# Rescheduling of the first phase of a fused conditional-linear and ternary FFN kernel: order of DMA loads and transposes, GpSimd scaling and sums, ScalarE abs-sums and rounds, VectorE ternary pieces, and the PE weight-mean matmuls

A Trainium2 kernel in raw Bass, reviewed for correctness before it was run.

## The reference

~~~python
import numpy as np
import jax
import jax.numpy as jnp
def _softmax(x, axis=-1):
    return jax.nn.softmax(x, axis=axis)
def _gelu(x):
    return jax.nn.gelu(x, approximate=True)
def _silu(x):
    return jax.nn.silu(x)
def _sigmoid(x):
    return jax.nn.sigmoid(x)
def _layernorm(x, axis=-1, eps=1e-05):
    m = jnp.mean(x, axis=axis, keepdims=True)
    v = jnp.var(x, axis=axis, keepdims=True)
    return (x - m) / jnp.sqrt(v + eps)
def _scatter_add(tgt, idx, src, axis=0):
    return tgt.at[idx].add(src)
def _segment_sum(src, seg, n):
    return jax.ops.segment_sum(src, seg, n)
kernel_name = 'mk_adaln_ffn_d1_seqx_r2_b1612b'
def setup_inputs(seed: int=0):
    np.random.seed(seed)
    _w = jnp.asarray
    def _rec_inputs():
        import jax
        import jax.numpy as jnp
        _rk = jax.random.key(seed)
        x = 7.22e-05 + 1 * jax.random.normal(jax.random.fold_in(_rk, 1), (2, 2048, 512), jnp.float32)
        _lenS = 2048 - jax.random.randint(jax.random.fold_in(_rk, 7), (2,), 0, max(1, 2048 // 4) + 1, jnp.int32)
        _lenS2 = 2048 - jax.random.randint(jax.random.fold_in(_rk, 8), (2,), 0, max(1, 2048 // 4) + 1, jnp.int32)
        cond_8 = jax.random.uniform(jax.random.fold_in(_rk, 11), (2, 8), jnp.float32, 0.0, 0.999837)
        return (x, cond_8)
    x, cond_8 = _rec_inputs()
    def _L0_cond_setup():
        import jax, jax.numpy as jnp
        import numpy as np
        key = jax.random.key(seed)
        k1, k2, k3, k4, k5 = jax.random.split(key, 5)
        B, N, T, O, G = (32, 128, 512, 512, 8)
        x = jax.random.normal(k1, (B, N, T), dtype=jnp.float32)
        y = jax.random.uniform(k2, (B, G), dtype=jnp.float32)
        weight = jax.random.normal(k3, (G, O, T), dtype=jnp.float32) * (1.0 / np.sqrt(T))
        mask = jax.random.uniform(k4, (O, T), dtype=jnp.float32)
        bias = jax.random.normal(k5, (O,), dtype=jnp.float32)
        return {'x': x, 'y': y, 'weight': weight, 'mask': mask, 'bias': bias}
    _L0_cond_all = _L0_cond_setup()
    _L0_cond_in = {k: v for k, v in _L0_cond_all.items() if k in ('weight', 'mask', 'bias')}
    del _L0_cond_all
    def _L0_ffn_setup():
        import jax, jax.numpy as jnp
        import numpy as np
        HIDDEN = 512
        INNER = 2048
        def _weight_quant(w):
            scale = 1.0 / jnp.clip(jnp.mean(jnp.abs(w)), 1e-05)
            wq = jnp.clip(jnp.round(w * scale), -1.0, 1.0) / scale
            return w + jax.lax.stop_gradient(wq - w)
        def _act_quant(x):
            scale = 127.0 / jnp.clip(jnp.max(jnp.abs(x), axis=-1, keepdims=True), 1e-05)
            xq = jnp.clip(jnp.round(x * scale), -128.0, 127.0) / scale
            return x + jax.lax.stop_gradient(xq - x)
        def _bitlinear(x, w):
            return jnp.einsum('bsi,oi->bso', _act_quant(x), _weight_quant(w))
        key = jax.random.key(seed)
        k0, k1, k2, k3 = jax.random.split(key, 4)
        x = jax.random.normal(k0, (4, 1024, HIDDEN), dtype=jnp.float32)
        w_gate = jax.random.normal(k1, (INNER, HIDDEN), dtype=jnp.float32) / np.sqrt(HIDDEN)
        w_up = jax.random.normal(k2, (INNER, HIDDEN), dtype=jnp.float32) / np.sqrt(HIDDEN)
        w_down = jax.random.normal(k3, (HIDDEN, INNER), dtype=jnp.float32) / np.sqrt(INNER)
        return {'x': x, 'w_gate': w_gate, 'w_up': w_up, 'w_down': w_down}
    _L0_ffn_all = _L0_ffn_setup()
    _L0_ffn_in = {k: v for k, v in _L0_ffn_all.items() if k in ('w_gate', 'w_up', 'w_down')}
    del _L0_ffn_all
    return {'x': x, 'cond_8': cond_8, 'L0_cond_weight': _L0_cond_in['weight'], 'L0_cond_mask': _L0_cond_in['mask'], 'L0_cond_bias': _L0_cond_in['bias'], 'L0_ffn_w_gate': _L0_ffn_in['w_gate'], 'L0_ffn_w_up': _L0_ffn_in['w_up'], 'L0_ffn_w_down': _L0_ffn_in['w_down']}
def reference(x, cond_8, L0_cond_weight, L0_cond_mask, L0_cond_bias, L0_ffn_w_gate, L0_ffn_w_up, L0_ffn_w_down):
    import jax
    import jax.numpy as jnp
    def _L0_cond_ref(x, y, weight, mask, bias):
        import jax, jax.numpy as jnp
        import numpy as np
        masked_w = weight * mask[None, :, :]
        w_bot = jnp.einsum('bg,got->bot', y, masked_w)
        return jnp.einsum('bnt,bot->bno', x, w_bot) + bias
    def _L0_ffn_ref(x, w_gate, w_up, w_down):
        import jax, jax.numpy as jnp
        import numpy as np
        HIDDEN = 512
        INNER = 2048
        def _weight_quant(w):
            scale = 1.0 / jnp.clip(jnp.mean(jnp.abs(w)), 1e-05)
            wq = jnp.clip(jnp.round(w * scale), -1.0, 1.0) / scale
            return w + jax.lax.stop_gradient(wq - w)
        def _act_quant(x):
            scale = 127.0 / jnp.clip(jnp.max(jnp.abs(x), axis=-1, keepdims=True), 1e-05)
            xq = jnp.clip(jnp.round(x * scale), -128.0, 127.0) / scale
            return x + jax.lax.stop_gradient(xq - x)
        def _bitlinear(x, w):
            return jnp.einsum('bsi,oi->bso', _act_quant(x), _weight_quant(w))
        gate = jax.nn.silu(_bitlinear(x, w_gate))
        up = _bitlinear(x, w_up)
        return _bitlinear(gate * up, w_down)
    x = x + _L0_ffn_ref(_L0_cond_ref(x, cond_8, L0_cond_weight, L0_cond_mask, L0_cond_bias), L0_ffn_w_gate, L0_ffn_w_up, L0_ffn_w_down)
    return x
_drawn_inputs = setup_inputs
def setup_inputs(seed=0):
    import zlib
    import numpy as np
    out = dict(_drawn_inputs(seed))
    spreads = {}
    factors = {}
    for name, (base, spread) in spreads.items():
        noise = np.random.default_rng([zlib.crc32(name.encode()), seed]).standard_normal(out[name].shape)
        drawn = base * np.exp(spread * noise) if base else spread * noise
        out[name] = jnp.asarray(drawn.astype(out[name].dtype))
    for name, factor in factors.items():
        out[name] = (out[name] * factor).astype(out[name].dtype)
    return out
~~~

## The kernel before

This version passed the check below.

Parts that the change does not touch are left out, as marked.

~~~python
from contextlib import ExitStack
import concourse.bass as bass
from concourse import mybir
F32 = mybir.dt.float32
BF16 = mybir.dt.bfloat16
F16 = mybir.dt.float16
ALU = mybir.AluOpType
ACT = mybir.ActivationFunctionType
AX = mybir.AxisListType
P = 128
BATCH, SEQ, HID, INNER, G = 2, 2048, 512, 2048, 8
TILES = BATCH * SEQ // P
HALF = TILES // BATCH
KH = HID // P
CH = INNER // 512
KI = INNER // P
PIECES = 4
T16 = P // G
BLOCKS = P // T16
EARLY = 6
FIRST = 3
XSLOTS = 8
LATE = TILES - 2
HSLOTS = 3
QSLOTS = 4
PLAIN = 8
SEEDED = 16
PAIR0 = SEEDED // 2
PAIR_END = LATE // 2
COND_C = 6
SUM_TILE = 10
SUM_PAIR = {9: 1, 12: 2}
SUM_BANK = (6, 7, 7)
ROUND = 12582912.0
QMAX = 127.0
FLOOR = 1e-5
GATE, UP, MIX = 4, 0, 6
A, B, GA, GB, LAST = 2, 3, (4, 6), (5, 7), (6, 7, UP)
GFIRST = 3
GROUPS = HALF - GFIRST
GSTEP = 2 * GFIRST
LATE_SLICES = {(0, 1): (0, 0), (0, 3): (0, 1), (1, 0): (0, 2), (1, 1): (0, 3), (1, 3): (1, 0), (2, 0): (1, 1),
               (2, 1): (1, 2), (2, 2): (1, 3)}
PAIRS = HALF - 1
NB = HID // 2
def cond_bank(t):
    if PLAIN <= t < SEEDED:
        return (t - PLAIN) % 6
    return t % 8 if t < PLAIN or t >= LATE else 2 * ((t // 2 - 7) % 3) + t % 2
def tiles_read(t):
    return t + 1 if t < PLAIN else PLAIN + t - LATE + 1
def pair_banks(r):
    return cond_bank(2 * r), cond_bank(2 * r + 1)
KB = KI // 2
QBUF = 4
LOOP = range(2, 7)
def build(nc, xT, x, y_col, wcond, mask, bias, w_gate, w_up, w_down, out):
    with ExitStack() as ctx:
        def sb(name, shape, dt):
            return ctx.enter_context(nc.sbuf_tensor(name, shape, dt))
        def sem(name):
            return ctx.enter_context(nc.semaphore(name))
        tern_gate = sb("tern_gate", [P, CH, KH, 512], F16)
        tern_up = sb("tern_up", [P, CH, KH, 512], F16)
        tern_down = sb("tern_down", [P, KI, HID], F16)
        mask_sb = tern_down[:, :, :].rearrange("p a n -> p (a n)").bitcast(F32).rearrange("p (b k n) -> p b k n", b=BATCH, k=KH)
        w_bot = sb("w_bot", [P, BATCH, KH, HID], F32)
        qT = sb("qT", [P, TILES, KH, P], F16)
        xT_sb = sb("xT_sb", [P, XSLOTS, KH, P], F32)
        wc = sb("wc", [P, KH, BLOCKS, HID], F32)
        raw_a = wc[:, 0:2].rearrange("p k g n -> p (k g n)").rearrange("p (a n) -> p a n", a=PIECES)
        raw_b = wc[:, 2:4].rearrange("p k g n -> p (k g n)").rearrange("p (a n) -> p a n", a=PIECES)
        low = wc[:, 0:2].rearrange("p k g n -> p (k g n)")
        combo = low[:, 0:4096].bitcast(F16).rearrange("p (i k n) -> p i k n", i=4, k=KB)
# ... lines 75 to 99 left out
        ones = sb("ones", [P, P], F32)
        abs_sum = sb("abs_sum", [P, 3, PIECES], F32)
        w_mean = sb("w_mean", [P, 4], F32)
        w_inv = sb("w_inv", [P, 4], F32)
# ... lines 104 to 120 left out
        ps = ctx.enter_context(nc.psum_tensor("ps", [P, 8, 512], F32))
# ... lines 122 to 124 left out
        s_wc = [[sem(f"s_wc{k}_{i}") for i in range(4)] for k in range(KH)]
        s_raw = [[sem(f"s_raw{m}_{a}") for a in range(PIECES)] for m in range(3)]
        s_xT = [sem(f"s_xT{i}") for i in range(XSLOTS)]
        s_qT = [sem(f"s_qT{i}") for i in range(QSLOTS)]
# ... lines 129 to 146 left out
        clipped = sem("clipped")
        tern_done = sem("tern_done")
        cond_psum = sem("cond_psum")
        h_ready = sem("h_ready")
# ... lines 151 to 203 left out
        abs_out = [tern_gate[:, :].rearrange("p c k n -> p c (k n)").bitcast(BF16),
                   tern_up[:, :].rearrange("p c k n -> p c (k n)").bitcast(BF16),
                   tern_down[:, :].rearrange("p (a k) n -> p a (k n)", a=PIECES).bitcast(BF16)]
        terns = [tern_gate[:, :].rearrange("p c k n -> p c (k n)"), tern_up[:, :].rearrange("p c k n -> p c (k n)"),
                 tern_down[:, :].rearrange("p (a k) n -> p a (k n)", a=PIECES)]
        def pair_shared(r):
            return cond_shared_sb[:, r % 2]
        block = ctx.enter_context(nc.Block())
        @block.sync
        def _(sp):
            def load_xT(t):
                if t >= XSLOTS:
                    sp.wait_ge(cond_psum, t - XSLOTS + 1)
                sp.dma_start(xT_sb[:, t % XSLOTS], xT[t]).then_inc(s_xT[t % XSLOTS], 16)
            def load_mask(b, k):
                sp.dma_start(mask_sb[:, b, k], mask[b, :, k]).then_inc(s_mask[b][k], 16)
            def load_wc(k):
                for i in range(4 if k > 0 else 0):
                    sp.dma_start(wc[:, k, 2 * i:2 * i + 2], wcond[k, :, 2 * i:2 * i + 2]).then_inc(s_wc[k][i], 16)
                load_mask(0, k)
            def load_raw(m, src, a):
                sp.dma_start(raws[m][:, a], src[a]).then_inc(s_raw[m][a], 16)
            def transpose_q(t):
                sp.wait_ge(q_ready, t + 1)
                sp.dma_start_transpose(qT[:, t], q_sb[:, t % QSLOTS]).then_inc(s_qT[t % QSLOTS], 16)
            sp.dma_start(y_sb[:, :], y_col).then_inc(s_small, 16)
            load_wc(0)
            for t in range(FIRST):
                load_xT(t)
            load_wc(1)
            for t in range(FIRST, EARLY):
                load_xT(t)
            load_wc(2)
            load_wc(3)
            for t in range(EARLY, XSLOTS):
                load_xT(t)
            sp.dma_start(bias_sb[:, :], bias.partition_broadcast(P)).then_inc(s_bias, 16)
            for a in range(PIECES):
                if a % 2 == 0:
                    sp.wait_ge(mix_psum, 2 * (a // 2 + 1))
                load_raw(0, w_gate, a)
            for t in range(8, 12):
                load_xT(t)
            transpose_q(0)
            for k in range(KH):
                load_mask(1, k)
            transpose_q(1)
            sp.wait_ge(mix_psum, 2 * KH)
            load_raw(1, w_up, 0)
            load_raw(1, w_up, 1)
            transpose_q(2)
            load_xT(12)
            load_xT(13)
            transpose_q(3)
            load_raw(1, w_up, 2)
            load_raw(1, w_up, 3)
            load_xT(14)
            for t in range(4, 8):
                transpose_q(t)
                load_xT(11 + t)
            load_xT(19)
            for a in range(2):
                sp.wait_ge(tern_done, a + 1)
                load_raw(2, w_down, a)
            for r in range(PLAIN // 2, PAIR_END):
                for t in (2 * r, 2 * r + 1):
                    transpose_q(t)
                for t in (2 * r + 10, 2 * r + 11):
                    if PAIR0 <= r + 1 and t < TILES:
                        load_xT(t)
                if r < 6:
                    sp.wait_ge(tern_done, r - 1)
                    load_raw(2, w_down, r - 2)
                    load_xT(2 * r + 12)
                    load_xT(2 * r + 13)
            for t in range(2):
                sp.dma_start(x_res[:, t], x[t]).then_inc(s_xres[t], 16)
            def transpose_q2(t):
                if t >= QBUF:
                    sp.wait_ge(down_psum, 7 * ((t - QBUF) // 2 + 1))
                for half in range(2):
                    sp.wait_ge(q2_ready[half], t + 1)
                    sp.dma_start_transpose(q2T[:, t % QBUF, KB * half:KB * half + KB, :],
                                           q2[:, 1024 * half:1024 * half + 1024]).then_inc(s_q2T[half], 16)
            def store(t):
                par = t % 2
                sp.wait_ge(result_ready, t + 1)
                sp.dma_start(out[t], result[:, par]).then_inc(s_store[par], 16)
                if t + 2 < LATE:
                    sp.dma_start(x_res[:, par], x[t + 2]).then_inc(s_xres[par], 16)
            for s in range(1, TILES):
                if s % 2 == 1 and s >= 5:
                    store(s - 5)
                    if s == TILES - 1:
                        transpose_q2(s - 1)
                    store(s - 4)
                if s < TILES - 1:
                    transpose_q2(s - 1)
                if s in (2, 3):
                    transpose_q(LATE + s - 2)
                if s == 4:
                    for q in range(QSLOTS):
                        sp.wait_ge(s_qT[q], 16 * (TILES // QSLOTS))
                    for i in range(2):
                        sp.dma_start(x_tail[:, i], x[LATE + i]).then_inc(s_xtail, 16)
            transpose_q2(TILES - 1)
            for t in (LATE - 2, LATE - 1):
                store(t)
            sp.wait_ge(last_ready, 1)
            sp.dma_start(out[LATE], h_sb[:, 0]).then_inc(s_last, 16)
            for half in range(2):
                cut = slice(NB * half, NB * half + NB)
                sp.wait_ge(last_ready, 2 + half)
                sp.dma_start(out[LATE + 1][:, cut], h_sb[:, 1, cut]).then_inc(s_last, 16)
            for par in range(2):
                sp.wait_ge(s_store[par], 16 * PAIRS)
            sp.wait_ge(s_last, 48)
        @block.gpsimd
        def _(pool):
# ... lines 323 to 327 left out
            def combine_gate(q):
                b11, b12 = tern_gate[:, q, 0:2], tern_gate[:, q + 2, 0:2]
                b21, b22 = tern_gate[:, q, 2:4], tern_gate[:, q + 2, 2:4]
                combos, done = gcombo[q], gcombo_ready[q]
                pool.wait_ge(tern_done, PIECES)
                pool.wait_ge(cond_psum, TILES if q == 0 else LATE)
                nc.gpsimd.tensor_tensor(combos[:, 0], b12, b11, ALU.subtract).then_inc(done, 1)
# ... lines 335 to 341 left out
                b21, b22 = w_bot[:, 1, 2:4, 0:NB], w_bot[:, 1, 2:4, NB:HID]
                pool.wait_ge(w_bot1_ready, KH)
                nc.gpsimd.tensor_tensor(cond_t[:, 0], b12, b11, ALU.subtract).then_inc(cond_t_ready, 1)
                nc.gpsimd.tensor_tensor(cond_t[:, 2], b22, b12, ALU.subtract).then_inc(cond_t_ready, 1)
                pool.wait_ge(cond_t_ready, 1)
                nc.gpsimd.tensor_tensor(cond_t[:, 1], b22, cond_t[:, 0], ALU.subtract).then_inc(cond_t_ready, 1)
                pool.wait_ge(cond_t_ready, 3)
                nc.gpsimd.tensor_tensor(cond_t[:, 3], b21, cond_t[:, 1], ALU.subtract).then_inc(cond_t_ready, 1)
            def apply_mask(k):
                pool.wait_ge(half_merged, 2 * k + 2)
                pool.wait_ge(s_mask[1][k], 16)
                nc.gpsimd.tensor_tensor(w_bot[:, 1, k], w_bot[:, 1, k], mask_sb[:, 1, k], ALU.mult).then_inc(w_bot1_ready, 1)
            def scale_piece(m, a):
                pool.wait_ge(mean_step, 3 * (m + 1))
                nc.gpsimd.tensor_scalar(raws[m][:, a], raws[m][:, a], w_inv[:, m:m + 1], ROUND, ALU.mult, ALU.add
                                        ).then_inc(scaled, 1)
            def pair_sum(r, i):
                s0, s1, n, sums = 2 * r % XSLOTS, 2 * r % XSLOTS + 1, r - PAIR0, x_sum[r % 2]
                a11, a12, a21, a22 = xT_sb[:, s0, 0:2], xT_sb[:, s0, 2:4], xT_sb[:, s1, 0:2], xT_sb[:, s1, 2:4]
                if i == 0:
                    for slot in (s0, s1):
                        pool.wait_ge(s_xT[slot], 16 * (2 * r // XSLOTS + 1))
                if n >= 2:
                    freed, count = ((cond_shared, n - 1), (cond_u2, n - 1), (cond_u3, n - 1), (cond_psum, 2 * r - 2))[i]
                    pool.wait_ge(freed, count)
                if i in (1, 3):
                    pool.wait_ge(x_sum_ready, 4 * n + (0, 1, 0, 2)[i])
                in0, in1, op = ((a21, a22, ALU.add), (sums[:, 0], a11, ALU.subtract), (a11, a21, ALU.subtract),
                                (a12, sums[:, 1], ALU.subtract))[i]
                nc.gpsimd.tensor_tensor(sums[:, i], in0, in1, op).then_inc(x_sum_ready, 1)
            def first_sums(r):
                pair_sum(r, 0)
                pair_sum(r, 1)
            def last_sums(r):
                pair_sum(r, 2)
                pair_sum(r, 3)
            scale_piece(0, 0)
            for k in range(KH):
                apply_mask(k)
            for a in range(1, PIECES):
                scale_piece(0, a)
            combine_cond()
            first_sums(8)
            last_sums(8)
            first_sums(9)
            scale_piece(1, 0)
            last_sums(9)
            scale_piece(1, 1)
            first_sums(10)
            scale_piece(1, 2)
            last_sums(10)
            scale_piece(1, 3)
            for r in range(11, 14):
                first_sums(r)
                last_sums(r)
            scale_piece(2, 0)
            first_sums(14)
            scale_piece(2, 1)
            last_sums(14)
            scale_piece(2, 2)
            scale_piece(2, 3)
            b11, b12 = tern_down[:, 0:KB, 0:NB], tern_down[:, 0:KB, NB:HID]
            b21, b22 = tern_down[:, KB:KI, 0:NB], tern_down[:, KB:KI, NB:HID]
            pool.wait_ge(tern_done, 3 * PIECES)
            nc.gpsimd.tensor_tensor(combo[:, 0], b12, b11, ALU.subtract).then_inc(combo_ready, 1)
            nc.gpsimd.tensor_tensor(combo[:, 2], b22, b12, ALU.subtract).then_inc(combo_ready, 1)
            def unit_of(t):
                pool.wait_ge(p_col, 3 * t + 1)
                nc.gpsimd.tensor_scalar(out_unit[:, t:t + 1], p_max[:, t % 2:t % 2 + 1], up_step[:, t:t + 1], w_mean[:, 2:3],
                                        ALU.mult, ALU.mult).then_inc(unit_done, 1)
            def finish_first(j):
                pool.wait_ge(c11_out, j + 1)
                pool.wait_ge(c12_out, j + 1)
                pool.wait_ge(s_xres[0], 16 * j + 16)
                nc.gpsimd.tensor_tensor(result[:, 0], result[:, 0], x_res[:, 0], ALU.add).then_inc(result_ready, 1)
            def scale_c22(j):
                pool.wait_ge(c22_done, j + 1)
                nc.gpsimd.tensor_scalar(result[:, 1, NB:HID], result[:, 1, NB:HID], out_unit[:, 2 * j + 1:2 * j + 2], 1.0,
                                        ALU.mult, ALU.mult).then_inc(c22_scaled, 1)
            def finish_second(j):
                pool.wait_ge(c21_out, j + 1)
                pool.wait_ge(c22_scaled, j + 1)
                pool.wait_ge(s_xres[1], 16 * j + 16)
                nc.gpsimd.tensor_tensor(result[:, 1], result[:, 1], x_res[:, 1], ALU.add).then_inc(result_ready, 1)
            def add_tiles(g, i):
                t0, t1, b = GSTEP + 2 * g, GSTEP + 2 * g + 1, g % 2
                a11, a12, a21, a22 = qT[:, t0, 0:2], qT[:, t0, 2:4], qT[:, t1, 0:2], qT[:, t1, 2:4]
                if i == 0:
                    if g == 0:
                        pool.wait_ge(cond_psum, TILES)
                        for q in range(QSLOTS):
# ... lines 433 to 468 left out
        def _(act):
            def abs_sum_piece(m, a):
                act.wait_ge(s_raw[m][a], 16)
                if m == 2 and a == 0:
# ... lines 473 to 488 left out
            def seed_tile(t):
# ... lines 490 to 494 left out
                nc.scalar.activation(ps[:, cond_bank(t)], bias_sb[:, :], ACT.Copy).then_inc(tile_seeded, 1)
            def seed_bias(r):
                act.wait_ge(h_rounded, 2 * r - 5)
                nc.scalar.activation(ps[:, pair_banks(r)[1], 0:NB], bias_sb[:, 0:NB], ACT.Copy).then_inc(cond_seeded, 1)
            def copy_first(r):
                b0, b1 = pair_banks(r)
                act.wait_ge(cond_first, r - PAIR0 + 1)
                act.wait_ge(h_rounded, 2 * r - 4)
                nc.scalar.activation(ps[:, b0, 0:NB], ps[:, b1, 0:NB], ACT.Copy).then_inc(cond_copied, 1)
            def pair_round(r, i):
# ... lines 505 to 507 left out
                nc.scalar.activation(h_sb[:, t % HSLOTS], ps[:, pair_banks(r)[i]], ACT.Copy, bias=ROUND, scale=h_inv[:, c:c + 1]
                                     ).then_inc(h_rounded, 1)
            def pair_convert(r):
                act.wait_ge(h_rounded, 2 * r + 2)
                cond_convert(2 * r)
# ... lines 513 to 629 left out
            def even_step(s):
# ... lines 631 to 636 left out
                    silu_chunk(s, 0)
                    silu_chunk(s, 1)
                if s > 0:
                    round_tile(s - 1, 1)
                if j is not None:
                    scale_c11(j)
                if g is not None:
                    convert(s - 2, 0, 1)
                    for q in range(2):
                        silu_block(g, q, 1)
                else:
                    silu_chunk(s, 2)
                if s == 0:
                    pair_round(PAIR_END - 1, 1)
                    pair_round(PAIR_END - 1, 0)
                    pair_convert(PAIR_END - 1)
                if s > 0:
                    convert(s - 1, 1, 0)
                if j is not None:
                    scale_c12(j)
                if s > 0:
                    convert(s - 1, 1, 1)
                if g is None:
                    silu_chunk(s, 3)
                if s == 2:
                    cond_round(LATE)
            for i in range(4):
                nc.scalar.dma_start(wc[:, 0, 2 * i:2 * i + 2], wcond[0, :, 2 * i:2 * i + 2]).then_inc(s_wc[0][i], 16)
            act.wait_ge(s_small, 16)
            nc.scalar.activation(warm[:, :], y_sb[:, 0:1], ACT.Silu)
            act.wait_ge(half_ready, 1)
            for k in range(KH):
                act.wait_ge(mix_psum, 2 * k + 1)
                for b in range(BATCH):
                    nc.scalar.activation(w_bot[:, b, k], ps[:, MIX], ACT.Copy, scale=half_on[:, b:b + 1]
                                         ).then_inc(half_copied, 1)
            def pair_tile(r):
                pair_round(r, 1)
                pair_round(r, 0)
                pair_convert(r)
            abs_sum_piece(0, 0)
            cond_round(0)
            seed_tile(8)
            seed_tile(9)
            abs_sum_piece(0, 1)
            cond_round(1)
            abs_sum_piece(0, 2)
            seed_tile(10)
            cond_round(2)
            abs_sum_piece(0, 3)
            cond_round(3)
            seed_tile(11)
            seed_tile(12)
            cond_round(4)
            cond_round(5)
            seed_tile(13)
            cond_round(6)
            abs_sum_piece(1, 0)
            cond_round(7)
            pair_tile(4)
            seed_tile(14)
            seed_tile(15)
            abs_sum_piece(1, 1)
            abs_sum_piece(1, 2)
            pair_tile(5)
            seed_bias(8)
            abs_sum_piece(1, 3)
            pair_tile(6)
            seed_bias(9)
            copy_first(8)
            for r in range(PAIR0 + 1, PAIR_END):
                copy_first(r)
                pair_round(r - 2, 1)
                if r + 1 < PAIR_END:
                    seed_bias(r + 1)
                pair_round(r - 2, 0)
                pair_convert(r - 2)
                if r in (9, 10, 11):
                    abs_sum_piece(2, r - 9)
                if r == 11:
                    abs_sum_piece(2, 3)
            pair_round(PAIR_END - 2, 1)
            pair_round(PAIR_END - 2, 0)
            pair_convert(PAIR_END - 2)
            for s in range(0, TILES, 2):
                even_step(s)
                odd_step(s + 1)
            scale_c11(PAIRS - 1)
            for half in range(2):
                convert(TILES - 1, 1, half)
            scale_c12(PAIRS - 1)
            scale_c21(PAIRS - 1)
        @block.vector
        def _(dve):
            def mix_weights():
                dve.wait_ge(ident_ready, 1)
                nc.vector.tensor_reduce(fold[:, :], ident[:, :].rearrange("p (g m) -> p m g", m=T16), AX.X, ALU.add
                                        ).then_inc(fold_ready, 1)
                nc.vector.tensor_reduce(half_on[:, :], ident[:, :].rearrange("p (c h m) -> p h c m", h=2, m=T16), AX.XY,
                                        ALU.add).then_inc(half_ready, 1)
                dve.wait_ge(s_small, 16)
                dve.wait_ge(fold_ready, 1)
                for i, b in enumerate((0, 1, 0)):
                    nc.vector.tensor_scalar(mix_w[:, T16 * i:T16 * i + T16], fold[:, :], y_sb[:, b:b + 1], None, ALU.mult
                                            ).then_inc(mix_w_ready, 1)
                dve.wait_ge(half_ready, 1)
            def merge_halves(k):
                for b in range(BATCH):
                    dve.wait_ge(mix_psum, 2 * k + 2)
                    dve.wait_ge(half_copied, 2 * k + b + 1)
                    nc.vector.scalar_tensor_tensor(out=w_bot[:, b, k], in0=ps[:, MIX + 1], scalar=half_on[:, 1 - b:2 - b],
                                                   in1=w_bot[:, b, k], op0=ALU.mult, op1=ALU.add).then_inc(half_merged, 1)
                    if b == 0:
                        apply_mask(k)
            def apply_mask(k):
                dve.wait_ge(half_merged, 2 * k + 1)
                dve.wait_ge(s_mask[0][k], 16)
                nc.vector.tensor_tensor(w_bot[:, 0, k], w_bot[:, 0, k], mask_sb[:, 0, k], ALU.mult).then_inc(w_bot0_ready, 1)
            def weight_mean(m):
                dve.wait_ge(abs_all_done, m + 1)
                nc.vector.tensor_reduce(w_mean[:, 3:4], ps[:, SUM_BANK[m], 0:PIECES], AX.X, ALU.add).then_inc(mean_step, 1)
                dve.wait_ge(mean_step, 3 * m + 1)
                nc.vector.tensor_scalar(w_mean[:, m:m + 1], w_mean[:, 3:4], 1.0 / (HID * INNER), FLOOR, ALU.mult, ALU.max
# ... lines 760 to 762 left out
            def ternary_piece(m, a):
                n = PIECES * m + a
                dve.wait_ge(scaled, n + 1)
                nc.vector.tensor_scalar(terns[m][:, a], raws[m][:, a], -ROUND, 1.0, ALU.add, ALU.min).then_inc(clipped, 1)
                dve.wait_ge(clipped, n + 1)
                nc.vector.tensor_scalar(terns[m][:, a], terns[m][:, a], -1.0, None, ALU.max).then_inc(tern_done, 1)
            def cond_tile(t):
                slot = t % HSLOTS
# ... lines 771 to 782 left out
            def bias_difference():
                dve.wait_ge(s_bias, 16)
                nc.vector.tensor_tensor(bias_diff[:, :], bias_sb[:, NB:HID], bias_sb[:, 0:NB], ALU.subtract
                                        ).then_inc(bias_diff_ready, 1)
            def pair_share(r):
                dve.wait_ge(bias_diff_ready, 1)
                dve.wait_ge(cond_shared, r - PAIR0 + 1)
                nc.vector.tensor_tensor(pair_shared(r), ps[:, COND_C, 0:NB], bias_diff[:, :], ALU.add
                                        ).then_inc(cond_shared_out, 1)
            def pair_seed(r):
                b0, b1 = pair_banks(r)
                dve.wait_ge(cond_u2, r - PAIR0 + 1)
                dve.wait_ge(cond_shared_out, r - PAIR0 + 1)
                nc.vector.tensor_tensor(ps[:, b0, NB:HID], ps[:, b1, 0:NB], pair_shared(r), ALU.add).then_inc(cond_summed, 1)
            def pair_c22(r):
                b1 = pair_banks(r)[1]
                dve.wait_ge(cond_u3, r - PAIR0 + 1)
                dve.wait_ge(cond_shared_out, r - PAIR0 + 1)
                nc.vector.tensor_tensor(ps[:, b1, NB:HID], ps[:, b1, 0:NB], pair_shared(r), ALU.add).then_inc(cond_c22, 1)
            def pair_largest(r):
                b0, c = pair_banks(r)[0], 4 + 2 * (r % 2)
                dve.wait_ge(cond_psum, 2 * r + 2)
# ... lines 805 to 918 left out
                if j is not None and par == 0:
                    add_blocks(j, 2, b0, b1)
                product(s, par, 2, g)
                if isinstance(s, int) and s == 0:
                    ternary_piece(2, 3)
                if isinstance(s, int) and s == 2:
                    combine_down(3, 2)
                largest(s, par, 0, 0, 3)
                product(s, par, 3, g)
                if j is not None and par == 0:
                    sum_c22(j)
                largest(s, par, 1, 3, 4)
                if not (isinstance(s, int) and s < 2):
                    dve.wait_ge(unit_done, s - 1)
                dve.wait_ge(part_ready, 2 * s + 2)
                nc.vector.tensor_scalar(p_max[:, par:par + 1], p_part[:, par, 0:1], p_part[:, par, 1:2], column(p_floor, s),
                                        ALU.max, ALU.max).then_inc(p_col, 1)
                dve.wait_ge(p_col, 3 * s + 1)
                nc.vector.reciprocal(p_inv[:, par:par + 1], p_max[:, par:par + 1]).then_inc(p_col, 1)
                dve.wait_ge(p_col, 3 * s + 2)
                nc.vector.tensor_scalar(p_scale[:, par:par + 1], p_inv[:, par:par + 1], QMAX, None, ALU.mult
                                        ).then_inc(p_col, 1)
            def round_last():
                dve.wait_ge(p_col, 3 * TILES)
                for half in range(2):
                    cut = prod[:, 1, 1024 * half:1024 * half + 1024]
                    nc.vector.tensor_scalar(cut, cut, p_scale[:, 1:2], ROUND, ALU.mult, ALU.add).then_inc(last_rounded, 1)
            mix_weights()
            for k in range(KH):
                merge_halves(k)
            dve.wait_ge(s_bias, 16)
            bias_difference()
            for t in range(PLAIN):
                cond_tile(t)
                if t == 6:
                    weight_mean(0)
            ternary_piece(0, 0)
            pair_largest(4)
            ternary_piece(0, 1)
            pair_largest(5)
            ternary_piece(0, 2)
            pair_largest(6)
            ternary_piece(0, 3)
            pair_share(8)
            for r in range(PAIR0 + 1, PAIR_END):
                pair_seed(r - 1)
                pair_largest(r - 2)
                pair_share(r)
                pair_c22(r - 1)
                if r == 9:
                    weight_mean(1)
                    units(0)
                if 10 <= r < 10 + PIECES:
                    ternary_piece(1, r - 10)
                if r == 12:
                    weight_mean(2)
                if r == 14:
                    ternary_piece(2, 0)
            pair_seed(PAIR_END - 1)
            pair_largest(PAIR_END - 2)
            pair_c22(PAIR_END - 1)
            ternary_piece(2, 1)
            pair_largest(PAIR_END - 1)
            step(0, 0)
            step(1, 1)
            step(2, 0, LATE)
            step(3, 1, LATE + 1, j=0, b0=0)
            units(1)
            dve.wait_ge(units_ready, 8)
            for s in range(4, 4 * LOOP[0]):
                step(s, s % 2, j=(s - 4 + s % 2) // 2, b0=(s - 4 + s % 2) % QBUF,
                     g=(s - GSTEP) // 2 if s >= GSTEP else None)
            with dve.Fori(LOOP[0], LOOP[-1] + 1, 1) as u:
                step(4 * u, 0, j=2 * u - 2, b0=0, g=2 * u - GFIRST)
                step(4 * u + 1, 1, j=2 * u - 1, b0=2, g=2 * u - GFIRST)
                step(4 * u + 2, 0, j=2 * u - 1, b0=2, g=2 * u + 1 - GFIRST)
                step(4 * u + 3, 1, j=2 * u, b0=0, g=2 * u + 1 - GFIRST)
            for s in range(4 * LOOP[-1] + 4, TILES):
                step(s, s % 2, j=(s - 4 + s % 2) // 2, b0=(s - 4 + s % 2) % QBUF, g=(s - GSTEP) // 2)
            round_last()
            sum_seed(PAIRS - 1)
            add_blocks(PAIRS - 1, 2, (LATE - 2) % QBUF, (LATE - 1) % QBUF)
            sum_c22(PAIRS - 1)
            finish_last(0)
            for c in range(2):
                finish_last(1, c)
        @block.tensor
        def _(pe):
            def cond_products(t, ks):
                seeded = PLAIN <= t < SEEDED
                for k in ks:
                    ins = nc.tensor.matmul(ps[:, cond_bank(t)], xT_sb[:, t % XSLOTS, k], w_bot[:, t // HALF, k],
# ... lines 1011 to 1135 left out
            early_products(KH - 1, range(FIRST, EARLY))
            def abs_total(m):
                if m == 0:
                    pe.wait_ge(ones_ready, 1)
                pe.wait_ge(h_ready, (7, 8, 8)[m])
                pe.wait_ge(abs_done, PIECES * (m + 1))
                if m == 2:
                    pe.wait_ge(mean_step, 4)
                nc.tensor.matmul(ps[:, SUM_BANK[m], 0:PIECES], ones[:, :], abs_sum[:, m], start=True, stop=True
                                 ).then_inc(abs_all_done, 1)
            def pair_product(r, i):
                b, n, (b0, b1) = 2 * r // HALF, r - PAIR0, pair_banks(r)
                s0, s1, sums, combos = 2 * r % XSLOTS, 2 * r % XSLOTS + 1, x_sum[r % 2], cond_t
                if i == 0:
# ... lines 1150 to 1170 left out
                w = w_bot[:, b]
                place = (ps[:, COND_C, 0:NB], ps[:, b1, 0:NB], ps[:, b0, 0:NB], ps[:, b1, 0:NB], ps[:, b1, 0:NB],
                         ps[:, b0, NB:HID], ps[:, b1, 0:NB])[i]
                for k in range(2):
                    tile, weight = ((sums[:, 0, k], combos[:, 0, k]), (xT_sb[:, s0, k], w[:, k, 0:NB]),
                                    (xT_sb[:, s0, 2 + k], w[:, 2 + k, 0:NB]), (sums[:, 1, k], combos[:, 1, k]),
                                    (sums[:, 2, k], combos[:, 2, k]), (sums[:, 3, k], w[:, 2 + k, NB:HID]),
                                    (xT_sb[:, s1, 2 + k], combos[:, 3, k]))[i]
                    ins = nc.tensor.matmul(place, tile, weight, start=(i == 0 and k == 0), stop=(k == 1),
                                           skip_group_check=(i > 0))
                if i == 0:
                    ins.then_inc(cond_shared, 1)
                if i == 1:
                    ins.then_inc(cond_first, 1)
                if i == 3:
                    ins.then_inc(cond_u2, 1)
                if i == 4:
                    ins.then_inc(cond_u3, 1)
                if i == 6:
                    ins.then_inc(cond_psum, 2)
            for t in range(EARLY, SEEDED):
                if t == SUM_TILE:
                    abs_total(0)
                pe.wait_ge(s_xT[t % XSLOTS], 16 * (t // XSLOTS + 1))
                if t == MIX:
                    pe.wait_ge(half_copied, 2 * KH)
                elif t == MIX + 1:
                    pe.wait_ge(half_merged, 2 * KH)
                else:
                    pe.wait_ge(tile_seeded, t - PLAIN + 1)
                cond_products(t, range(KH))
            for r in range(PAIR0, PAIR_END):
                if r == HALF // 2:
                    pe.wait_ge(w_bot1_ready, KH)
                pair_product(r, 1)
                pair_product(r, 0)
                if r in SUM_PAIR:
                    abs_total(SUM_PAIR[r])
                if r > PAIR0:
                    pair_product(r - 1, 4)
                    pair_product(r - 1, 5)
                pair_product(r, 2)
                pair_product(r, 3)
                if r > PAIR0:
                    pair_product(r - 1, 6)
            for s in range(3):
                if s < 2:
                    pe.wait_ge(s_qT[s], 16)
                else:
                    for q in range(QSLOTS):
                        pe.wait_ge(s_qT[q], 16 * ((LATE - 1 - q) // QSLOTS + 1))
                if s == 0:
                    pe.wait_ge(tern_done, PIECES)
                    pe.wait_ge(h_rounded, LATE - 4)
                    gate_chunk(0, 0)
                    pair_product(PAIR_END - 1, 4)
                    pair_product(PAIR_END - 1, 5)
                    gate_chunk(0, 1)
                    pair_product(PAIR_END - 1, 6)
                    pe.wait_ge(h_rounded, LATE - 2)
                for c in range(CH):
                    if s == 0:
                        pe.wait_ge(tern_done, PIECES + c + 1)
                    if s > 0 or c >= 2:
                        gate_chunk(s, c)
                    up_chunk(s, c)
                    if (s, c) in LATE_SLICES:
                        i, k = LATE_SLICES[s, c]
                        t = LATE + i
                        if k == 0:
                            pe.wait_ge(mean_step, 7)
                            pe.wait_ge(cond_shared_out, PAIR_END - PAIR0)
                            pe.wait_ge(s_xT[t % XSLOTS], 16 * (t // XSLOTS + 1))
                        cond_products(t, [k])
            pe.wait_ge(h_rounded, LATE)
            def step(s, odd, j, b0, g, gb):
                first = isinstance(j, int) and j == 0
                for i in range(CH):
                    if isinstance(s, int) and s < GSTEP - 1:
                        chunk(s, i)
# ... lines 1251 to 1302 left out
def kernel(x, cond_8, L0_cond_weight, L0_cond_mask, L0_cond_bias, L0_ffn_w_gate, L0_ffn_w_up, L0_ffn_w_down):
# ... lines 1304 to 1314 left out
    arrays = {
# ... lines 1316 to 1320 left out
        "bias": a(np.asarray(L0_cond_bias)),
        "w_gate": a(np.asarray(L0_ffn_w_gate).reshape(CH, 512, KH, P).transpose(0, 3, 2, 1).reshape(PIECES, P, 2048)),
        "w_up": a(np.asarray(L0_ffn_w_up).reshape(CH, 512, KH, P).transpose(0, 3, 2, 1).reshape(PIECES, P, 2048)),
        "w_down": a(np.asarray(L0_ffn_w_down).reshape(HID, PIECES, 4, P).transpose(1, 3, 2, 0).reshape(PIECES, P, 2048)),
    }
    nc = bacc.Bacc("TRN2", target_bir_lowering=False, num_devices=1)
    aps = {n: nc.dram_tensor(n, v.shape, mybir.dt.from_np(v.dtype), kind="ExternalInput").ap() for n, v in arrays.items()}
    out = nc.dram_tensor("out", (TILES, P, HID), F32, kind="ExternalOutput").ap()
# ... lines 1329 to 1332 left out
~~~

## The change

The change rebalances the phase in which the conditional-linear tiles are computed while the three FFN weight matrices are loaded, averaged and made ternary. The SP queue issues transposes and xT loads earlier and spreads the w_down pieces over four trips. GpSimd interleaves weight scaling with the Strassen-style pair sums, and ScalarE defers each pair's convert behind seeds and abs-sums. VectorE finds pair maxima before ternary work, and the third weight mean moves one pair later, so that no engine waits on work it does not yet need.

~~~diff
--- before.py
+++ after.py
@@ -28,9 +28,8 @@
 PAIR0 = SEEDED // 2
 PAIR_END = LATE // 2
 COND_C = 6
 SUM_TILE = 10
-SUM_PAIR = {9: 1, 12: 2}
 SUM_BANK = (6, 7, 7)
 ROUND = 12582912.0
 QMAX = 127.0
 FLOOR = 1e-5
@@ -244,39 +243,40 @@
                 load_raw(0, w_gate, a)
             for t in range(8, 12):
                 load_xT(t)
             transpose_q(0)
+            transpose_q(1)
             for k in range(KH):
                 load_mask(1, k)
-            transpose_q(1)
+            transpose_q(2)
+            transpose_q(3)
+            for t in range(12, 16):
+                load_xT(t)
+            transpose_q(4)
+            transpose_q(5)
             sp.wait_ge(mix_psum, 2 * KH)
             load_raw(1, w_up, 0)
             load_raw(1, w_up, 1)
-            transpose_q(2)
-            load_xT(12)
-            load_xT(13)
-            transpose_q(3)
+            transpose_q(6)
+            transpose_q(7)
+            load_xT(16)
+            load_xT(17)
             load_raw(1, w_up, 2)
+            load_xT(18)
+            load_xT(19)
             load_raw(1, w_up, 3)
-            load_xT(14)
-            for t in range(4, 8):
-                transpose_q(t)
-                load_xT(11 + t)
-            load_xT(19)
-            for a in range(2):
-                sp.wait_ge(tern_done, a + 1)
-                load_raw(2, w_down, a)
             for r in range(PLAIN // 2, PAIR_END):
                 for t in (2 * r, 2 * r + 1):
                     transpose_q(t)
-                for t in (2 * r + 10, 2 * r + 11):
-                    if PAIR0 <= r + 1 and t < TILES:
-                        load_xT(t)
-                if r < 6:
-                    sp.wait_ge(tern_done, r - 1)
-                    load_raw(2, w_down, r - 2)
-                    load_xT(2 * r + 12)
-                    load_xT(2 * r + 13)
+                if r in (4, 5, 7):
+                    load_xT(2 * (r + 6 - r // 7))
+                    load_xT(2 * (r + 6 - r // 7) + 1)
+                if r < 8:
+                    sp.wait_ge(tern_done, r - 3)
+                    load_raw(2, w_down, r - 4)
+                if r in (8, 9):
+                    load_xT(2 * (r + 5))
+                    load_xT(2 * (r + 5) + 1)
             for t in range(2):
                 sp.dma_start(x_res[:, t], x[t]).then_inc(s_xres[t], 16)
             def transpose_q2(t):
                 if t >= QBUF:
@@ -374,27 +374,31 @@
                 pair_sum(r, 1)
             def last_sums(r):
                 pair_sum(r, 2)
                 pair_sum(r, 3)
-            scale_piece(0, 0)
             for k in range(KH):
                 apply_mask(k)
-            for a in range(1, PIECES):
-                scale_piece(0, a)
+            scale_piece(0, 0)
             combine_cond()
+            scale_piece(0, 1)
             first_sums(8)
+            scale_piece(0, 2)
             last_sums(8)
+            scale_piece(0, 3)
             first_sums(9)
+            last_sums(9)
             scale_piece(1, 0)
-            last_sums(9)
+            first_sums(10)
             scale_piece(1, 1)
-            first_sums(10)
+            last_sums(10)
+            first_sums(11)
             scale_piece(1, 2)
-            last_sums(10)
+            last_sums(11)
             scale_piece(1, 3)
-            for r in range(11, 14):
-                first_sums(r)
-                last_sums(r)
+            first_sums(12)
+            last_sums(12)
+            first_sums(13)
+            last_sums(13)
             scale_piece(2, 0)
             first_sums(14)
             scale_piece(2, 1)
             last_sums(14)
@@ -669,12 +673,11 @@
                 act.wait_ge(mix_psum, 2 * k + 1)
                 for b in range(BATCH):
                     nc.scalar.activation(w_bot[:, b, k], ps[:, MIX], ACT.Copy, scale=half_on[:, b:b + 1]
                                          ).then_inc(half_copied, 1)
-            def pair_tile(r):
+            def pair_rounds(r):
                 pair_round(r, 1)
                 pair_round(r, 0)
-                pair_convert(r)
             abs_sum_piece(0, 0)
             cond_round(0)
             seed_tile(8)
             seed_tile(9)
@@ -690,32 +693,33 @@
             cond_round(4)
             cond_round(5)
             seed_tile(13)
             cond_round(6)
-            abs_sum_piece(1, 0)
             cond_round(7)
-            pair_tile(4)
+            pair_rounds(4)
             seed_tile(14)
             seed_tile(15)
+            pair_convert(4)
+            abs_sum_piece(1, 0)
+            pair_rounds(5)
+            seed_bias(8)
             abs_sum_piece(1, 1)
-            abs_sum_piece(1, 2)
-            pair_tile(5)
-            seed_bias(8)
-            abs_sum_piece(1, 3)
-            pair_tile(6)
+            pair_convert(5)
+            pair_rounds(6)
             seed_bias(9)
             copy_first(8)
+            abs_sum_piece(1, 2)
+            abs_sum_piece(1, 3)
+            pair_convert(6)
             for r in range(PAIR0 + 1, PAIR_END):
                 copy_first(r)
                 pair_round(r - 2, 1)
                 if r + 1 < PAIR_END:
                     seed_bias(r + 1)
                 pair_round(r - 2, 0)
+                if r < 13:
+                    abs_sum_piece(2, r - 9)
                 pair_convert(r - 2)
-                if r in (9, 10, 11):
-                    abs_sum_piece(2, r - 9)
-                if r == 11:
-                    abs_sum_piece(2, 3)
             pair_round(PAIR_END - 2, 1)
             pair_round(PAIR_END - 2, 0)
             pair_convert(PAIR_END - 2)
             for s in range(0, TILES, 2):
@@ -951,28 +955,28 @@
             for t in range(PLAIN):
                 cond_tile(t)
                 if t == 6:
                     weight_mean(0)
+            pair_largest(4)
             ternary_piece(0, 0)
-            pair_largest(4)
+            pair_largest(5)
+            pair_largest(6)
             ternary_piece(0, 1)
-            pair_largest(5)
             ternary_piece(0, 2)
-            pair_largest(6)
+            pair_share(8)
             ternary_piece(0, 3)
-            pair_share(8)
             for r in range(PAIR0 + 1, PAIR_END):
                 pair_seed(r - 1)
                 pair_largest(r - 2)
                 pair_share(r)
                 pair_c22(r - 1)
                 if r == 9:
                     weight_mean(1)
                     units(0)
+                if r == 13:
+                    weight_mean(2)
                 if 10 <= r < 10 + PIECES:
                     ternary_piece(1, r - 10)
-                if r == 12:
-                    weight_mean(2)
                 if r == 14:
                     ternary_piece(2, 0)
             pair_seed(PAIR_END - 1)
             pair_largest(PAIR_END - 2)
@@ -1203,15 +1207,17 @@
                 if r == HALF // 2:
                     pe.wait_ge(w_bot1_ready, KH)
                 pair_product(r, 1)
                 pair_product(r, 0)
-                if r in SUM_PAIR:
-                    abs_total(SUM_PAIR[r])
+                if r == 9:
+                    abs_total(1)
                 if r > PAIR0:
                     pair_product(r - 1, 4)
                     pair_product(r - 1, 5)
                 pair_product(r, 2)
                 pair_product(r, 3)
+                if r == 12:
+                    abs_total(2)
                 if r > PAIR0:
                     pair_product(r - 1, 6)
             for s in range(3):
                 if s < 2:
~~~

## The check

The check is the build for the chip, then a run in the instruction-level simulator with its race detector on. The run must end, and the outputs must be finite and agree with the reference within bounds. The ways it can end:

A. it passes
B. a data race: two accesses to the same memory (SBUF, PSUM or DRAM) that nothing orders, a PSUM bank conflict among them
C. a semaphore race: a wait that different increments can meet, or an increment or clear that is not ordered with a wait and can change what the wait sees
D. deadlock or hang: instructions wait on each other for ever, whether the build finds the cycle, the simulator stops, or the run times out
E. NaN or inf turns up in an output or on the way
F. wrong values: finite, but they differ from the reference by more than the check allows
G. a read of memory that was never written or still holds another tile's data, or an access out of bounds
H. the build refuses the kernel: no space, an operand or instruction that the hardware rules do not allow, or a check of the builder such as low-precision accumulation
I. the chip stops the program with an error

## The review, before the run

Constants: TILES 32, XSLOTS 8, PLAIN 8, SEEDED 16, LATE 30. Pairs r = 8..14 cover tiles 16..29. Tiles 30 and 31 are the late tiles.

**xT loads, counted tile by tile (least trust).** `load_xT` is local to the SP block, and that block is shown whole.
- Before the loop, SP loads 0..7, 8..11, 12..15, 16, 17, 18 and 19.
- In the loop, `2 * (r + 6 - r // 7)` gives 20,21 at r=4, 22,23 at r=5 and 24,25 at r=7.
- `2 * (r + 5)` gives 26,27 at r=8 and 28,29 at r=9. Nothing follows.
- The old expression `(2 * r + 10, 2 * r + 11)` also ran at r=10 and loaded 30,31. The new text has no trip for them, and nothing later in the SP block calls `load_xT`.

**Who needs them.** PE, in the s=0 pass at c=1, meets `LATE_SLICES[(0, 1)] = (0, 0)`, so t=30 and k=0. It executes `pe.wait_ge(s_xT[t % XSLOTS], 16 * (t // XSLOTS + 1))`, which is s_xT[6] >= 64.
- Slot 6 now receives tiles 6, 14 and 22, which is 48. The wait can never be met.
- Slot 7 has the same shortfall for tile 31 (7, 15, 23).
- PE stops, so cond_psum never covers tiles 30 and 31 and q_ready never reaches 31. SP would in turn stop at `transpose_q(LATE + s - 2)`.
- PE cannot run on with tile 22's bytes, because the wait comes before the read. The result is a hang, not wrong values.

**Does anything break before that point?**
- w_gate to w_down reuse of raw_a: `sp.wait_ge(tern_done, r - 3)` before `load_raw(2, w_down, r - 4)` is still piece a behind tern_done >= a+1. The ternary pieces of gate keep their order. Safe.
- raw_b: the `mix_psum` 2*KH wait still precedes the first w_up load. Safe.
- mask b=1: loads come after transpose_q(1), which needs only early ScalarE rounds. GpSimd now masks first and waits on s_mask. No cycle.
- q_sb and transposes: the order 0..29 is unchanged. pair_convert(5) needs transposes 6,7 and pair_convert(6) needs 8,9. Both are reachable with cond_psum at most 12.
- h_sb, three slots: pair_convert(4) still precedes pair_rounds(5), and 5 precedes 6. Safe.
- abs_total(1) at r=9 needs abs_done 8. ScalarE reaches piece (1,3) after copy_first(8), which needs pair_product(8,1) and the rounds of pair 5, which come earlier on ScalarE. No cycle.
- abs_total(2) at r=12 needs abs_done 12. Piece (2,3) is loaded at SP r=7, which needs cond_psum 18 (pair 8) and q_ready 16. ScalarE runs it at r=12 after pair_round(10,·), and pair 10 finishes on PE at r=11. Reachable.
- weight_mean(2) at VectorE r=13 follows abs_total(2). The bank 7 reuse by mean 2 is still guarded by mean_step >= 4, and by the late tile through mean_step >= 7.
- GpSimd: scale_piece(1,0) waits for mean_step 6, and everything VectorE needs before weight_mean(1) (sums 8 and 9) is already issued. scale_piece(2,0) follows sums 13, and weight_mean(2) needs no sums beyond pair 13. No cycle.
- first_sums(8) still follows a mean_step >= 3 wait through scale_piece(0,0).
- xT slot reuse: loads wait on cond_psum t-7, and PE's products wait on x_sum_ready, so GpSimd reads are covered.
- Slightly open: seed_tile(14) and seed_tile(15) now precede pair_convert(4), and their waits are not shown. They overwrite banks 0 and 1, which pair_rounds(4) has just read on the same engine. The sibling `seed_bias` waits explicitly on h_rounded, so the same is likely here.
- Also not shown: reuse of the h_inv columns by pair_largest(6). The old order did not protect it either, so its wait must be explicit.

Shapes, dtypes and arithmetic are untouched by the reordering.

Chances: A 2%, B 4%, C 1%, D 90%, E 0.5%, F 1%, G 1%, H 0.3%, I 0.2%.
Forecast: D.

## The result

The version deadlocked.

~~~text
DeadlockException: Deadlock detected!
simulate(): machine quiescent with 13 timeline(s) still parked — deadlock:
  core 0 I-1197: parked on SemWait { wait: SyncWait { sync_type: semaphore, id: 193, ant_name: Some("gate_psum"), wait_mode: sem_ge_imm, wait_value: Some(3), wait_reg: None }, receive_overhead_ns: 4 }
  core 0 I-202: parked on SemWait { wait: SyncWait { sync_type: semaphore, id: 191, ant_name: Some("q_ready"), wait_mode: sem_ge_imm, wait_value: Some(29), wait_reg: None }, receive_overhead_ns: 0 }
  core 0 I-2547: parked on SemWait { wait: SyncWait { sync_type: semaphore, id: 195, ant_name: Some("silu_ready"), wait_mode: sem_ge_imm, wait_value: Some(3), wait_reg: None }, receive_overhead_ns: 11 }
  core 0 I-3762: parked on DeviceAcquire { device: Engine { engine: PE, component: WAIT_STAGE }, role: OTHER, parts: DeviceParts { mask: 65535, mode: 0 } }
  core 0 I-3762: parked on SemWait { wait: SyncWait { sync_type: semaphore, id: 144, ant_name: Some("s_xT6"), wait_mode: sem_ge_imm, wait_value: Some(64), wait_reg: None }, receive_overhead_ns: 29 }
  core 0 I-3764: parked on DeviceAcquire { device: Engine { engine: PE, component: WAIT_STAGE }, role: OTHER, parts: DeviceParts { mask: 65535, mode: 0 } }
  core 0 I-598: parked on SemWait { wait: SyncWait { sync_type: semaphore, id: 172, ant_name: Some("tern_done"), wait_mode: sem_ge_imm, wait_value: Some(12), wait_reg: None }, receive_overhead_ns: 35 }
  core 0 I-599: parked on DeviceAcquire { device: Engine { engine: Pool, component: WAIT_STAGE }, role: OTHER, parts: DeviceParts { mask: 65535, mode: 0 } }
  core 0 I-601: parked on DeviceAcquire { device: Engine { engine: Pool, component: WAIT_STAGE }, role: OTHER, parts: DeviceParts { mask: 65535, mode: 0 } }
  core 0 I-603: parked on DeviceAcquire { device: Engine { engine: Pool, component: WAIT_STAGE }, role: OTHER, parts: DeviceParts { mask: 65535, mode: 0 } }
  core 0 I-605: parked on DeviceAcquire { device: Engine { engine: Pool, component: WAIT_STAGE }, role: OTHER, parts: DeviceParts { mask: 65535, mode: 0 } }
  The program has branches, so an instruction said to be still to come may never run.
  Core 0: PE is stuck at I-3762 (Matmult, kernel.py:1014): s_xT6 (Sem144) is 48 and must be >= 64. Everything found on this core that adds to it has run; SP I-148 (DMACopy, kernel.py:216) is the last in program order.
  Core 0: SP is stuck at I-202 (DmaTransposeAnt, kernel.py:227): q_ready (Sem191) is 28 and must be >= 29. ACT I-1207 (Activation, kernel.py:485) would add 1, but comes 7 instructions after I-1197, where ACT is stuck; 3 more instructions would add to it.
[cut]
~~~

## The repair

A later version passed the same check. Against the failing version:

~~~diff
--- before.py
+++ after.py
@@ -267,19 +267,19 @@
             for r in range(PLAIN // 2, PAIR_END):
                 for t in (2 * r, 2 * r + 1):
                     transpose_q(t)
                 if r in (4, 5, 7):
                     load_xT(2 * (r + 6 - r // 7))
                     load_xT(2 * (r + 6 - r // 7) + 1)
                 if r < 8:
                     sp.wait_ge(tern_done, r - 3)
                     load_raw(2, w_down, r - 4)
-                if r in (8, 9):
+                if r in (8, 9, 10):
                     load_xT(2 * (r + 5))
                     load_xT(2 * (r + 5) + 1)
             for t in range(2):
                 sp.dma_start(x_res[:, t], x[t]).then_inc(s_xres[t], 16)
             def transpose_q2(t):
                 if t >= QBUF:
                     sp.wait_ge(down_psum, 7 * ((t - QBUF) // 2 + 1))
                 for half in range(2):
                     sp.wait_ge(q2_ready[half], t + 1)
~~~

## Why

**The fault.** The change rewrote the loads of `xT` in the SP loop and dropped one trip. The old text ran `for t in (2 * r + 10, 2 * r + 11)` under `PAIR0 <= r + 1 and t < TILES`, which gives tiles 24,25 at r=7, 26,27 at r=8, 28,29 at r=9 and 30,31 at r=10. The new text loads 20,21 at r=4, 22,23 at r=5 and 24,25 at r=7. Then `if r in (8, 9):` loads 26,27 and 28,29. No other `load_xT` call reaches tiles 30 and 31, before or after this loop.

**The count.** Each load adds 16 to `s_xT[t % XSLOTS]`. Slot 6 receives tiles 6, 14 and 22, so it ends at 48. PE reaches `LATE_SLICES[(0, 1)] = (0, 0)` at s=0, c=1, so t = 30 and k = 0. It executes `pe.wait_ge(s_xT[t % XSLOTS], 16 * (t // XSLOTS + 1))`, which asks for 16 * 4 = 64. The tool says the same: "s_xT6 (Sem144) is 48 and must be >= 64. Everything found on this core that adds to it has run". The root is a missing increment, not a cycle.

**How the other engines stop.**
- PE, in code order, issues `gate_chunk(0, 0)` and `gate_chunk(0, 1)`, then the late slice at c=1, and `gate_chunk(0, 2)` only at c=2. PE holds at the late slice, so the third gate chunk is never issued.
- ScalarE waits for `gate_psum` at 3. In `even_step(0)` the call `silu_chunk(s, 2)` stands before `pair_convert(PAIR_END - 1)`, so the converts of tiles 28 and 29 never run. The body of `silu_chunk` is left out, so placing the wait there is an inference.
- SP, still in its loop at r=14, waits in `transpose_q(28)` for `q_ready` at 29, which that pair's convert would supply. The tool reports `q_ready` at 28 and ScalarE stuck 7 instructions before the one that would add.
- The parked wait for `silu_ready` at 3 is most likely VectorE's: the messages printed do not name its engine, and the body of `product` is left out. In VectorE's step for s=0, `ternary_piece(2, 3)` follows `product(s, par, 2, g)`, which fits `tern_done` not reaching 12.
- GpSimd stops at `pool.wait_ge(tern_done, 3 * PIECES)`.

All of these are downstream of PE. Releasing SP alone would not help, since no `load_xT` follows its stop.

**The repair.** It changes one line, to `if r in (8, 9, 10):`. At r=10 this loads tiles 30 and 31, bringing slots 6 and 7 to 64. The loads wait for `cond_psum` at 23 and 24. Pair 11 supplies these on PE's trip r=12, well before the late slice, and the repaired version ran to its end.

This is a cure. PE's late products read those slots, and without the load they hold tiles 22 and 23. Weakening the wait would have computed on the wrong tiles (not run). The repaired version also passed the comparison of values.

The rest of the reordering (transposes, `load_raw`, `scale_piece`, `abs_sum_piece`, `pair_convert`, `weight_mean(2)`, `abs_total(2)`) stays in the repaired version and has nothing to do with the fault.

**Not settled.** Tile 31 would meet the same shortfall on slot 7 at (1, 3). The run stopped before that.

## On a chip

Yes: PE would wait on a semaphore that no remaining instruction raises, and the execution would end in a timeout. This rests on the counts in the code and on the Trainium skill's page "Debugging Trainium Hangs", which names unsatisfiable semaphore waits as a cause of hangs; no run on a chip is shown.

## The review in hindsight

The review named the fault and the letter. The deciding step was to list every `load_xT` tile by tile: "The old expression `(2 * r + 10, 2 * r + 11)` also ran at r=10 and loaded 30,31. The new text has no trip for them". Setting "6, 14 and 22, which is 48" against the wait for 64 gave the tool's exact numbers.

One consequence was wrong. The review rightly said that `q_ready` never reaches 31, but went on: "SP would in turn stop at `transpose_q(LATE + s - 2)`". SP stopped earlier, in `transpose_q(28)`, waiting for 29. To stop where the review said, SP would have needed pair 14 converted. The printed order, with the reported `gate_psum` wait for 3, shows otherwise: `even_step` puts `pair_convert(PAIR_END - 1)` after `silu_chunk(s, 2)`, and PE issues `gate_chunk(0, 2)` only after the late slice at c=1. The letter did not depend on this.

The two places left open, the early `seed_tile(14)` and `seed_tile(15)` and the reuse of the `h_inv` columns, are unchanged in the repaired version, which passed with the race detector on.

## What to carry to other kernels

When a change spreads loads over new loop trips or rewrites their index formula, list every tile that the old and the new text load and compare the two sets, the last tiles above all. Then, for each slot's semaphore, total the increments and set them against the largest value any engine waits for. A reported wait far from the edit, such as `q_ready` or `gate_psum` here, may only be downstream: look for the parked wait whose increments have all run.
